# A change to a kernel

A Trainium2 kernel in Tile for eight cores. Each change is traced through the code before it is run; then its result is given, and at the end why.

## The reference

~~~python
import numpy as np
import jax
import jax.numpy as jnp
def _softmax(x, axis=-1):
    return jax.nn.softmax(x, axis=axis)
def _gelu(x):
    return jax.nn.gelu(x, approximate=True)
def _silu(x):
    return jax.nn.silu(x)
def _sigmoid(x):
    return jax.nn.sigmoid(x)
def _layernorm(x, axis=-1, eps=1e-05):
    m = jnp.mean(x, axis=axis, keepdims=True)
    v = jnp.var(x, axis=axis, keepdims=True)
    return (x - m) / jnp.sqrt(v + eps)
def _scatter_add(tgt, idx, src, axis=0):
    return tgt.at[idx].add(src)
def _segment_sum(src, seg, n):
    return jax.ops.segment_sum(src, seg, n)
kernel_name = 'mk_cond_resid_d2_seqx_r2_7f5997'
def setup_float32(seed: int=0):
    np.random.seed(seed)
    _w = jnp.asarray
    def _rec_inputs():
        import jax
        import jax.numpy as jnp
        _rk = jax.random.key(0)
        x = -0.000125 + 0.9999 * jax.random.normal(jax.random.fold_in(_rk, 1), (8, 512, 512), jnp.float32)
        _lenS = 512 - jax.random.randint(jax.random.fold_in(_rk, 7), (8,), 0, max(1, 512 // 4) + 1, jnp.int32)
        _lenS2 = 512 - jax.random.randint(jax.random.fold_in(_rk, 8), (8,), 0, max(1, 512 // 4) + 1, jnp.int32)
        cond_1024 = 0.00513981 + 1.0024 * jax.random.normal(jax.random.fold_in(_rk, 11), (8, 512), jnp.float32)
        return (x, cond_1024)
    x, cond_1024 = _rec_inputs()
    def _L0_cond_setup():
        import jax, jax.numpy as jnp
        import numpy as np
        IN_FEATURES = 512
        OUT_FEATURES = 512
        BATCH = 32
        SEQ = 512
        EPS = 1e-08
        key = jax.random.key(0)
        k1, k2, k3 = jax.random.split(key, 3)
        Efou = jax.random.normal(k1, (BATCH, SEQ, IN_FEATURES), dtype=jnp.float32)
        y = jax.random.normal(k2, (BATCH, IN_FEATURES), dtype=jnp.float32)
        weight = jax.random.normal(k3, (IN_FEATURES, OUT_FEATURES), dtype=jnp.float32)
        return {'Efou': Efou, 'y': y, 'weight': weight}
    _L0_cond_all = _L0_cond_setup()
    _L0_cond_in = {k: v for k, v in _L0_cond_all.items() if k in ('weight',)}
    del _L0_cond_all
    def _L1_cond_setup():
        import jax, jax.numpy as jnp
        import numpy as np
        EPS = 1e-08
        key = jax.random.key(0)
        ks = jax.random.split(key, 8)
        B, S, D, H = (8, 1024, 512, 512)
        scale = 1.0 / np.sqrt(D)
        return {'input_seq': jax.random.normal(ks[0], (B, S, D), dtype=jnp.float32), 'initial_hidden': jax.random.normal(ks[1], (B, H), dtype=jnp.float32), 'W_f': jax.random.normal(ks[2], (H, D), dtype=jnp.float32) * scale, 'b_f': jnp.zeros((H,), dtype=jnp.float32), 'W_i': jax.random.normal(ks[3], (H, D), dtype=jnp.float32) * scale, 'b_i': jnp.zeros((H,), dtype=jnp.float32), 'W_h': jax.random.normal(ks[4], (H, D), dtype=jnp.float32) * scale, 'b_h': jnp.zeros((H,), dtype=jnp.float32)}
    _L1_cond_all = _L1_cond_setup()
    _L1_cond_in = {k: v for k, v in _L1_cond_all.items() if k in ('W_f', 'b_f', 'W_i', 'b_i', 'W_h', 'b_h')}
    del _L1_cond_all
    return {'x': x, 'cond_1024': cond_1024, 'L0_cond_weight': _L0_cond_in['weight'], 'L1_cond_W_f': _L1_cond_in['W_f'], 'L1_cond_b_f': _L1_cond_in['b_f'], 'L1_cond_W_i': _L1_cond_in['W_i'], 'L1_cond_b_i': _L1_cond_in['b_i'], 'L1_cond_W_h': _L1_cond_in['W_h'], 'L1_cond_b_h': _L1_cond_in['b_h']}
def reference_float32(x, cond_1024, L0_cond_weight, L1_cond_W_f, L1_cond_b_f, L1_cond_W_i, L1_cond_b_i, L1_cond_W_h, L1_cond_b_h):
    import jax
    import jax.numpy as jnp
    def _L0_cond_ref(Efou, y, weight):
        import jax, jax.numpy as jnp
        import numpy as np
        IN_FEATURES = 512
        OUT_FEATURES = 512
        BATCH = 32
        SEQ = 512
        EPS = 1e-08
        scale = 1.0 / np.sqrt(np.float32(weight.shape[0]))
        ys = y * scale
        d = jax.lax.rsqrt(jnp.einsum('bi,io->bo', ys * ys, weight * weight) + EPS)
        out = jnp.einsum('bsi,io->bso', Efou * ys[:, None, :], weight) * d[:, None, :]
        return out
    def _L1_cond_ref(input_seq, initial_hidden, W_f, b_f, W_i, b_i, W_h, b_h):
        import jax, jax.numpy as jnp
        import numpy as np
        EPS = 1e-08
        forget_gate = jax.nn.sigmoid(jnp.einsum('bsd,hd->bsh', input_seq, W_f) + b_f)
        input_gate = jax.nn.sigmoid(jnp.einsum('bsd,hd->bsh', input_seq, W_i) + b_i)
        gate_sum = forget_gate + input_gate + EPS
        forget_norm = forget_gate / gate_sum
        input_norm = input_gate / gate_sum
        candidate = jnp.einsum('bsd,hd->bsh', input_seq, W_h) + b_h
        new_info = input_norm * candidate
        log_ret = jnp.log(forget_norm + EPS)
        log_cumprod = jnp.cumsum(log_ret, axis=1)
        B, _, H = log_cumprod.shape
        padded = jnp.concatenate([jnp.zeros((B, 1, H), dtype=log_cumprod.dtype), log_cumprod], axis=1)
        scaling = jnp.exp(log_cumprod[:, -1:, :] - padded[:, :-1, :])
        hidden = jnp.cumsum(scaling * new_info, axis=1)
        hidden = hidden + jnp.exp(log_cumprod) * initial_hidden[:, None, :]
        return hidden
    x = x + _L0_cond_ref(x, cond_1024, L0_cond_weight)
    x = x + _L1_cond_ref(x, cond_1024, L1_cond_W_f, L1_cond_b_f, L1_cond_W_i, L1_cond_b_i, L1_cond_W_h, L1_cond_b_h)
    return x
_drawn_inputs = setup_float32
def setup_float32(seed=0):
    import zlib
    import numpy as np
    out = dict(_drawn_inputs(seed))
    spreads = {'L1_cond_b_f': (0.0, 0.8), 'L1_cond_b_i': (0.0, 0.8), 'L1_cond_b_h': (0.0, 0.8)}
    factors = {'L1_cond_W_f': 6.228, 'L1_cond_W_i': 7.557, 'L1_cond_W_h': 4.47}
    for name, (base, spread) in spreads.items():
        noise = np.random.default_rng([zlib.crc32(name.encode()), seed]).standard_normal(out[name].shape)
        drawn = base * np.exp(spread * noise) if base else spread * noise
        out[name] = jnp.asarray(drawn.astype(out[name].dtype))
    for name, factor in factors.items():
        out[name] = (out[name] * factor).astype(out[name].dtype)
    return out
def setup_inputs():
    return {k: jnp.asarray(v).astype(jnp.bfloat16) for k, v in setup_float32(0).items()}
def reference(**inputs):
    out = reference_float32(**{k: v.astype(jnp.float32) for k, v in inputs.items()})
    return jax.tree.map(lambda v: v.astype(jnp.bfloat16), out)
~~~

## The kernel

This version passes the check below.

~~~python
import math
from concourse import mybir
import concourse.bass as bass
from concourse.libnrt import (
    PhysicalAddress,
    get_dma_mask_from_physical,
    logical_to_physical_core_id,
)
ACT = mybir.ActivationFunctionType
OP = mybir.AluOpType
ET = mybir.EngineType
BF = mybir.dt.bfloat16
F32 = mybir.dt.float32
F16 = mybir.dt.float16
GATES = ("L1_cond_W_f", "L1_cond_W_i", "L1_cond_W_h")
EPS = 1e-8
BIG = 1e23
SCALE = 2.0**-63
P = 128
S = 512
D = 512
HC = 256
NH = D // HC
CORES = 8
DIE = 4
NT = D // P
INV = (2, 3)
FIRST = range(8)
ORDER = (0, 2, 1, 3)
def input_shard_spec():
    b = ("core_a", "core_b", "hbm")
    gate = (("core_a", "core_b"), "hbm")
    return {"x": (b, None, None), "cond_1024": (b, None), **{w: gate for w in GATES}}
def _target(arm):
    base = arm.logical - arm.logical % CORES
    return [
        logical_to_physical_core_id(base + r, arm.node_id_4, trn_type="TRN2")
        for r in range(CORES)
    ]
def _sem(n, rank):
    return 11 + FIRST.index(n) if n in FIRST and rank >= DIE else 3 + n
def _engines(arm, phys, ranks):
    return sum(bin(get_dma_mask_from_physical(phys[r], phys[0])).count("1") for r in ranks)
def kernel(tc, ins, outs):
    nc = tc.nc
    out = outs[0]
    x, cond, W = ins["x"], ins["cond_1024"], ins["L0_cond_weight"]
    gate_w = [ins[w] for w in GATES]
    gate_b = [ins["L1_cond_b_f"], ins["L1_cond_b_i"], ins["L1_cond_b_h"]]
    V, A, G, T = nc.vector, nc.scalar, nc.gpsimd, nc.tensor
    with (
        tc.sbuf_pool(name="sb", bufs=1) as sb,
        tc.tile_pool(name="ps", bufs=1, space=bass.MemoryType.PSUM) as ps,
    ):
        def t(name, shape, dt=BF):
            return sb.tile(shape, dt, name=name)
        def bank(tag, bufs):
            def make(name, shape=(P, 512), dt=F32):
                return ps.tile(list(shape), dt, name=name, tag=tag, bufs=bufs)
            return make
        atile, gtile = bank("a", 4), bank("g", 4)
        crow = t("crow", [NT, P])
        cbn = t("cbn", [P, 3 * NT])
        gn = t("gn", [P, 3, 2 * P])
        xn = t("xn", [P, 4, D])
        wn = t("wn", [P, 4, D])
        xv = x[0].rearrange("(c p) i -> p c i", p=P)
        wv = W.rearrange("(k p) o -> p k o", p=P)
        nc.sync.dma_start(out=xn[:, 0:2], in_=xv[:, 0:2])
        nc.sync.dma_start(out=crow[:], in_=cond.rearrange("u (k q) -> (u k) q", q=P))
        nc.sync.dma_start(out=xn[:, 2:4], in_=xv[:, 2:4])
        nc.sync.dma_start(out=wn[:, 0:1], in_=wv[:, 0:1])
        for g in range(3):
            nc.sync.dma_start(out=gn[:, g], in_=gate_w[g][:, :])
        for ks in (slice(1, 2), slice(2, 4)):
            nc.sync.dma_start(out=wn[:, ks], in_=wv[:, ks])
        for g in range(3):
            nc.sync.dma_start(out=cbn[:, g * NT : (g + 1) * NT], in_=gate_b[g].rearrange("(k q) -> q k", q=P))
        ident = t("ident", [P, P])
        ones = t("ones", [P, 512])
        epsc = t("epsc", [P, 1], F32)
        h0 = t("h0", [P, NT], F32)
        cb = t("cb", [P, 3 * NT], F32)
        nb = t("nb", [P, 3 * NT], F32)
        ys = t("ys", [P, NT], F32)
        mine = [t(f"mine{g}", [P, 2 * P]) for g in range(3)]
        every = [t(f"every{g}", [P, CORES, 2 * P]) for g in range(3)]
        xT = t("xT", [P, 4, S])
        ws = t("ws", [P, 4, D])
        wsq = t("wsq", [P, 4, D])
        dl = t("dl", [P, NT], F32)
        tot = t("tot", [P, 3], F32)
        dd = t("dd", [P, NT], F32)
        x1T = t("x1T", [P, 4, S])
        x1m = t("x1m", [P, 2, S])
        dh0 = t("dh0", [P, NT, P])
        pieces = [(hh, st) for hh in range(NH) for st in range(4)]
        big = [t(f"big{n}", [P, CORES, HC]) for n in range(len(pieces))]
        res = [t(f"res{n}", [P, HC]) for n in range(len(pieces))]
        rT = [t(f"rT{st}", [P, D]) for st in range(4)]
        tri = [t(f"tri{hh}", [P, P]) for hh in range(NH)]
        low = t("low", [P, P])
        pre = [t(f"pre{hh}", [P, 2, S + 1], F32) for hh in range(NH)]
        ep = [t(f"ep{hh}", [P, 2, S]) for hh in range(NH)]
        H = [
            dict(
                ab=t(f"ab{n}", [P, 2, S], BF if n in INV else F32),
                q=t(f"q{n}", [P, S]),
                u=t(f"u{n}", [P, S]),
                w=t(f"w{n}", [P, S], F32),
                sF=t(f"sF{n}", [P, 2, S], F32),
                lgF=t(f"lgF{n}", [P, 2, S], F32),
                pre=pre[n // 2][:, n % 2],
                ar=t(f"ar{n}", [P, S], F32),
                ic=t(f"ic{n}", [P, S]),
                cc=t(f"cc{n}", [P, S]),
                er=t(f"er{n}", [P, S]),
                ep=ep[n // 2][:, n % 2],
                rn=t(f"rn{n}", [P, S]),
            )
            for n in range(NT)
        ]
        with (
            tc.collective(
                replica_groups=[list(range(CORES))],
                shared_outs=[b[:] for b in every + big],
                sems=3 + len(pieces) + len(FIRST) + 1,
            ) as cc,
            tc.manual_schedule(engines={ET.PE, ET.Activation, ET.DVE, ET.Pool}),
        ):
            A.preload_act_table_set("natural_log_exp_and_others")
            G.memset(ident[:], 0.0)
            G.affine_select(out=ident[:], in_=ident[:], compare_op=OP.not_equal, fill=1.0, base=0, pattern=[[-1, P]], channel_multiplier=1)
            V.memset(ones[:], 1.0)
            V.memset(epsc[:], EPS)
            for n in range(NT):
                V.memset(H[n]["pre"][:, 0:1], 0.0)
            V.memset(low[:], SCALE)
            all_k = [ones, low]
            for hh in range(NH):
                G.affine_select(out=tri[hh][:], in_=all_k[hh][:, 0:P], compare_op=OP.is_ge, fill=0.0, base=0, pattern=[[1, P]], channel_multiplier=-1)
            warm = atile("warm")
            def warmup(n):
                for _ in range(n):
                    T.matmul(warm[:], ones[:, 0:P], ones[:], start=True, stop=True)
            xp = [gtile(f"xp{k}", (P, 512), BF) for k in range(4)]
            def x_half(k, cs):
                for c in cs:
                    T.transpose(xp[k][:, c * P : (c + 1) * P], xn[:, c, k * P : (k + 1) * P], ident[:])
            mp = []
            def g_turn(g, make):
                mp.append(make(f"mp{g}", (P, 2 * P), BF))
                for k in range(2):
                    T.transpose(mp[g][:, k * P : (k + 1) * P], gn[:, g, k * P : (k + 1) * P], ident[:])
            def share(g, eng):
                eng(mine[g][:], mp[g][:])
                cc.remote_dma_broadcast_einops(every[g][:], mine[g][:], remote_sem=cc.sems[g], repeat="R p f -> S p R f")
            def scaled(k):
                V.tensor_scalar(ws[:, k], wn[:, k], ys[:, k : k + 1], None, OP.mult)
            warmup(4)
            for k in range(4):
                x_half(k, (0, 1))
            ccp = atile("ccp", (P, NT), BF)
            T.transpose(ccp[:], crow[:], ident[0:NT, 0:NT])
            V.tensor_scalar(ys[:], ccp[:], 1.0 / math.sqrt(D), None, OP.mult)
            V.tensor_copy(h0[:], ccp[:])
            x_half(0, (2, 3))
            V.tensor_copy(xT[:, 0, :], xp[0][:])
            x_half(1, (2, 3))
            g_turn(0, atile)
            share(0, V.tensor_copy)
            for k in (2, 3):
                x_half(k, (2, 3))
            A.activation(ws[:, 0], wn[:, 0], ACT.Identity, scale=ys[:, 0:1])
            V.tensor_copy(xT[:, 1, :], xp[1][:])
            A.copy(xT[:, 2, :], xp[2][:])
            scaled(1)
            A.activation(wsq[:, 1], wn[:, 1], ACT.Square, scale=ys[:, 1:2])
            G.tensor_tensor(wsq[:, 0], ws[:, 0], ws[:, 0], OP.mult)
            x1p = [atile(f"x1p{o}") for o in range(4)]
            def mix(k, o):
                T.matmul(x1p[o][:], ws[:, k, o * P : (o + 1) * P], xT[:, k, :], start=(k == 0), stop=(k == 3))
            for o in range(4):
                mix(0, o)
            g_turn(1, gtile)
            share(1, A.copy)
            A.copy(xT[:, 3, :], xp[3][:])
            for o in range(4):
                mix(1, o)
            for k in (2, 3):
                scaled(k)
            for k in (2, 3):
                V.tensor_tensor(wsq[:, k], ws[:, k], ws[:, k], OP.mult)
            mix(2, 0)
            vps = gtile("vps")
            for q in range(4):
                for v in range(4):
                    T.matmul(vps[:, v : v + 1], wsq[:, q, v * P : (v + 1) * P], ones[:, 0:1], start=(q == 0 and v == 0), stop=(q == 3 and v == 3))
            mix(3, 0)
            for o in (1, 2, 3):
                mix(2, o)
                mix(3, o)
            A.activation(dl[:], vps[:, 0:NT], ACT.Ln, bias=epsc[:])
            A.activation(dd[:], dl[:], ACT.Exp, scale=-0.5)
            for o in (1, 3):
                A.activation(x1m[:, o // 2], x1p[o][:], ACT.Identity, scale=dd[:, o : o + 1])
            for o in (0, 2):
                V.scalar_tensor_tensor(x1T[:, o], x1p[o][:], dd[:, o : o + 1], xT[:, o], OP.mult, OP.add)
            V.tensor_tensor(x1T[:, 1], x1m[:, 0], xT[:, 1], OP.add)
            def gate(p, g, n, ks):
                for k in ks:
                    w = every[g][:, 2 * n + k // 2, (k % 2) * P : (k % 2 + 1) * P]
                    T.matmul(p[:], w, x1T[:, k], start=(k == ORDER[0]), stop=(k == ORDER[-1]))
            def bias(g, n):
                return cb[:, g * NT + n : g * NT + n + 1]
            def sigmoid(p, g, n):
                A.activation(H[n]["ab"][:, g], p[:], ACT.Sigmoid, bias=bias(g, n))
            def sums(n):
                h = H[n]
                V.scalar_tensor_tensor(h["sF"][:, 0], h["ab"][:, 0], EPS, h["ab"][:, 1], OP.add, OP.add)
                V.scalar_tensor_tensor(h["sF"][:, 1], h["sF"][:, 0], EPS, h["ab"][:, 0], OP.mult, OP.add)
            def exps(p, g, n):
                A.activation(H[n]["ab"][:, g], p[:], ACT.Exp, scale=-1.0, bias=nb[:, g * NT + n : g * NT + n + 1])
            def invert(n):
                ab = H[n]["ab"][:]
                V.tensor_scalar(ab, ab, BIG, 1.0, OP.min, OP.add)
            def widen(n):
                V.tensor_scalar(H[n]["u"][:], H[n]["ab"][:, 1], EPS, 1.0, OP.mult, OP.add)
            def product(n):
                V.tensor_tensor(H[n]["q"][:], H[n]["ab"][:, 0], H[n]["u"][:], OP.mult)
            def scale_b(n):
                G.tensor_scalar(H[n]["w"][:], H[n]["ab"][:, 1], 1.0 / EPS, 0.0, OP.mult, OP.add)
            def sum_b(n):
                H[n]["s"] = gtile(f"s{n}")
                T.matmul(H[n]["s"][:], ident[:], H[n]["ab"][:, 1], start=True, stop=False)
            def sum_q(n):
                T.matmul(H[n]["s"][:], ident[:], H[n]["q"][:], start=False, stop=True)
            def sum_F(n):
                G.tensor_tensor(H[n]["sF"][:, 1], H[n]["q"][:], H[n]["w"][:], OP.add)
            def log_s(n):
                A.activation(H[n]["lgF"][:, 0], H[n]["s"][:], ACT.Ln, scale=SCALE, accum_out=tot[:, 0:1] if n == 3 else None)
            def log_F(n):
                A.activation(H[n]["lgF"][:, 1], H[n]["sF"][:, 1], ACT.Ln, scale=EPS * SCALE, accum_out=tot[:, 1:2] if n == 3 else None)
            def logs(n):
                h = H[n]
                A.activation(h["lgF"][:], h["sF"][:], ACT.Ln)
            def prefix(n, lo=0, hi=S):
                h = H[n]
                first = h["pre"][:, lo : lo + 1] if lo else 0.0
                V.tensor_tensor_scan(h["pre"][:, 1 + lo : 1 + hi], h["lgF"][:, 1, lo:hi], h["lgF"][:, 0, lo:hi], first, OP.add, OP.subtract)
            def cand(n):
                h = H[n]
                cp = atile(f"cp{n}")
                gate(cp, 2, n, ORDER)
                return cp
            def cand_dve(n, cp, lo=0, hi=S):
                h = H[n]
                V.scalar_tensor_tensor(h["ic"][:, lo:hi], cp[:, lo:hi], bias(2, n), h["ab"][:, 0 if n in INV else 1, lo:hi], OP.add, OP.mult)
            def cand_act(n, cp, lo=0, hi=S):
                A.activation(H[n]["cc"][:, lo:hi], cp[:, lo:hi], ACT.Identity, bias=bias(2, n))
            def cand_pool(n, lo=0, hi=S):
                h = H[n]
                G.tensor_tensor(h["ic"][:, lo:hi], h["cc"][:, lo:hi], h["ab"][:, 0, lo:hi], OP.mult)
            def argument(n, eng, lo=0, hi=S):
                h = H[n]
                eng.tensor_tensor(h["ar"][:, lo:hi], h["pre"][:, lo:hi], h["lgF"][:, 0, lo:hi], OP.add)
            def decay(n, lo=0, hi=S):
                h = H[n]
                A.activation(h["er"][:, lo:hi], h["ar"][:, lo:hi], ACT.Exp, scale=-1.0, bias=tot[:, 2:3] if n == 3 else h["pre"][:, S : S + 1])
            def weigh(n, lo=0, hi=S):
                h = H[n]
                V.tensor_tensor(h["rn"][:, lo:hi], h["ic"][:, lo:hi], h["er"][:, lo:hi], OP.mult)
            def carry(hh, lo=0, hi=S):
                A.activation(ep[hh][:, :, lo:hi], pre[hh][:, :, 1 + lo : 1 + hi], ACT.Exp)
            ops = {}
            def base(hh, st):
                op = ops[hh, st] = gtile(f"op{hh}{st}", (P, HC))
                for ht in range(2):
                    T.matmul(op[:, ht * P : (ht + 1) * P], x1T[:, 2 * hh + ht, st * P : (st + 1) * P], ident[:], start=(ht == 0), stop=False)
            def carried(hh, st, stop=False):
                op = ops[hh, st]
                for ht in range(2):
                    n = 2 * hh + ht
                    T.matmul(op[:, ht * P : (ht + 1) * P], H[n]["ep"][:, st * P : (st + 1) * P], dh0[:, n], start=False, stop=(stop and ht == 1))
            def head(hh, st):
                base(hh, st)
                carried(hh, st)
            def tail(hh, st, *ks):
                for k in ks or range(st + 1):
                    T.matmul(ops[hh, st][:], (tri[hh] if k == st else all_k[hh])[:, 0:P], rT[k][:, hh * HC : (hh + 1) * HC], start=False, stop=(k == st))
            def place(n):
                hh, st = pieces[n]
                return out[:, st * P : (st + 1) * P, hh * HC : (hh + 1) * HC].rearrange("b p o -> p b o")
            def send(n):
                for arm in tc.SwitchCoreId([ET.Pool], n=512):
                    if arm.logical % CORES == 0:
                        if n == 1:
                            nc.gpsimd.dma_start(out=place(n)[:, 0], in_=res[n][:])
                        continue
                    phys = _target(arm)
                    to = PhysicalAddress.from_phys(phys[0], node_id=arm.node_id_4)
                    rank = arm.logical % CORES
                    cc.remote_dma(
                        big[n][:, rank],
                        res[n][:],
                        remote_sem=cc.sems[_sem(n, rank)],
                        local_sem=cc.sems[-1],
                        pid=to.pnc,
                        routing_id=to.rid,
                        dma_engine_mask=get_dma_mask_from_physical(int(arm) % 128, phys[0]),
                    )
                    if n == len(pieces) - 1:
                        cc.wait_inc(
                            cc.sems[-1],
                            len(pieces) * _engines(arm, phys, [rank]),
                            acquire_for_writing=[r[:] for r in res],
                            block_collective=True,
                        )
            rt = {}
            def banks(hh, *groups):
                for sts in groups:
                    bank = atile(f"rt{hh}{sts[0]}", (P, len(sts), HC), BF)
                    for j, st in enumerate(sts):
                        rt[hh, st] = bank[:, j]
            def turn(hh, *sts):
                for ht in range(2):
                    for st in sts:
                        T.transpose(rt[hh, st][:, ht * P : (ht + 1) * P], H[2 * hh + ht]["rn"][:, st * P : (st + 1) * P], ident[:])
            def turned(hh, st, evac):
                evac(rT[st][:, hh * HC : (hh + 1) * HC], rt[hh, st])
            def piece(hh, st, eng):
                n = 4 * hh + st
                eng(res[n][:], ops[hh, st][:])
                send(n)
            def gates(n, fn):
                gp = [gtile(f"gp{n}{g}") for g in range(2)]
                for g in range(2):
                    gate(gp[g], g, n, ORDER)
                    if fn:
                        fn(gp[g], g, n)
                return gp
            gp = [gtile(f"gp0{g}") for g in range(2)]
            for g in range(2):
                cc.wait_inc(cc.sems[g], 16, acquire=[every[g][:]])
                gate(gp[g], g, 0, ORDER[:1])
            g_turn(2, gtile)
            share(2, V.tensor_copy)
            cc.wait_inc(cc.sems[2], 16, acquire=[every[2][:]])
            V.tensor_tensor(x1T[:, 3], x1m[:, 1], xT[:, 3], OP.add)
            for k in ORDER[1:]:
                for g in range(2):
                    gate(gp[g], g, 0, [k])
            V.tensor_copy(cb[:], cbn[:])
            V.tensor_scalar(nb[:], cbn[:], -1.0, None, OP.mult)
            for n in range(NT):
                V.tensor_scalar(dh0[:, n], ident[:], h0[:, n : n + 1], None, OP.mult)
            A.preload_act_table_set("sigmoid_and_others")
            kept = []
            def keep_warm(n):
                kept.append(gtile(f"keep{len(kept)}"))
                for _ in range(n):
                    T.matmul(kept[-1][:], ones[:, 0:P], ones[:], start=True, stop=True)
            for g in range(2):
                sigmoid(gp[g], g, 0)
            sums(0)
            gates(1, sigmoid)
            sums(1)
            A.preload_act_table_set("natural_log_exp_and_others")
            cps = [cand(0)]
            cand_dve(0, cps[0])
            gp = {n: gates(n, None) for n in INV}
            cps += [cand(n) for n in (1, 2)]
            logs(0)
            logs(1)
            prefix(0)
            argument(0, G)
            prefix(1)
            argument(1, G, 0, P)
            argument(1, G, P, S)
            for n in INV:
                for g in range(2):
                    exps(gp[n][g], g, n)
            one, two, three, four, rest = (0, P), (P, 2 * P), (2 * P, 3 * P), (3 * P, S), (2 * P, S)
            copy = V.tensor_copy
            invert(2)
            scale_b(2)
            widen(2)
            product(2)
            sum_F(2)
            sum_b(2)
            decay(0)
            decay(1, *one)
            cand_dve(1, cps[1])
            for n in range(2):
                weigh(n, *one)
            carry(0, *one)
            banks(0, (0, 1), (2, 3))
            turn(0, 0)
            head(0, 0)
            sum_q(2)
            decay(1, P, S)
            carry(0, P, 3 * P)
            invert(3)
            scale_b(3)
            turned(0, 0, copy)
            tail(0, 0)
            sum_b(3)
            widen(3)
            for n in range(2):
                weigh(n, P, S)
            piece(0, 0, A.copy)
            product(3)
            sum_F(3)
            turn(0, 1, 2, 3)
            for st in (1, 2, 3):
                turned(0, st, copy)
            head(0, 1)
            tail(0, 1)
            sum_q(3)
            log_s(2)
            log_F(2)
            piece(0, 1, A.copy)
            log_s(3)
            prefix(2)
            head(0, 2)
            tail(0, 2)
            cps.append(cand(3))
            base(0, 3)
            tail(0, 3, 0, 1, 2)
            log_F(3)
            argument(2, G, *one)
            piece(0, 2, A.copy)
            carry(0, *four)
            carried(0, 3)
            tail(0, 3, 3)
            G.tensor_tensor(tot[:, 2:3], tot[:, 1:2], tot[:, 0:1], OP.subtract)
            for part in (two, three, four):
                argument(2, G, *part)
            prefix(3, *one)
            argument(3, V, *one)
            for n in (3, 2):
                cand_dve(n, cps[n], *one)
            for n in INV:
                decay(n, *one)
            for n in (3, 2):
                weigh(n, *one)
            piece(0, 3, A.copy)
            carry(1, *one)
            prefix(3, *two)
            argument(3, G, *two)
            banks(1, (0,))
            keep_warm(1)
            turn(1, 0)
            head(1, 0)
            turned(1, 0, copy)
            tail(1, 0)
            cand_act(2, cps[2], P, S)
            cand_pool(2, *two)
            cand_dve(3, cps[3], *two)
            prefix(3, *three)
            argument(3, G, *three)
            for n in INV:
                decay(n, *two)
                weigh(n, *two)
            prefix(3, *four)
            piece(1, 0, A.copy)
            carry(1, *two)
            cand_pool(2, *three)
            cand_pool(2, *four)
            keep_warm(1)
            banks(1, (1,), (2,), (3,))
            turn(1, 1)
            head(1, 1)
            tail(1, 1, 0)
            turned(1, 1, copy)
            cand_dve(3, cps[3], *three)
            tail(1, 1, 1)
            for n in INV:
                decay(n, *three)
            piece(1, 1, A.copy)
            for n in INV:
                weigh(n, *three)
            argument(3, V, *four)
            cand_dve(3, cps[3], *four)
            base(1, 2)
            tail(1, 2, 0, 1)
            turn(1, 2)
            base(1, 3)
            tail(1, 3, 0, 1)
            carry(1, *three)
            turned(1, 2, copy)
            carried(1, 2)
            tail(1, 2, 2)
            tail(1, 3, 2)
            for n in INV:
                decay(n, *four)
                weigh(n, *four)
            piece(1, 2, A.copy)
            carry(1, *four)
            turn(1, 3)
            carried(1, 3)
            turned(1, 3, copy)
            tail(1, 3, 3)
            piece(1, 3, A.copy)
            for arm in tc.SwitchCoreId([ET.Pool, ET.SP], n=512):
                if arm.logical % CORES:
                    continue
                phys = _target(arm)
                for n in range(len(pieces)):
                    view = place(n)
                    if n != 1:
                        nc.sync.dma_start(out=view[:, 0], in_=res[n][:])
                    for ranks in (range(1, DIE), range(DIE, CORES)) if n in FIRST else (range(1, CORES),):
                        lo, hi = ranks[0], ranks[-1] + 1
                        cc.wait_inc(cc.sems[_sem(n, lo)], _engines(arm, phys, ranks), acquire=[big[n][:, lo:hi]])
                        nc.sync.dma_start(out=view[:, lo:hi], in_=big[n][:, lo:hi])
~~~

## The check

Each version is built for the chip and then run in the instruction-level simulator with its race detector on. The run must end, and the outputs must be finite and agree with the reference within bounds. A version can fail by a data race, a semaphore race, a deadlock, NaN or inf, wrong values, a read of memory that it has not written, or a refusal by the build. The simulator fills memory that was never written with NaN and refuses most reads of bytes that still belong to an earlier tile. Tile gives a tile its slot at its first write; tiles of one tag take their slots in the order in which the code first writes them, while other ready work may be reordered; a deadlock over slots is found when the kernel is built.

## Change 1, to the kernel above

~~~diff
--- before.py
+++ after.py
@@ -24,7 +24,7 @@
 CORES = 8
 DIE = 4
 NT = D // P
-INV = (2, 3)
+ON_PE = (2, 3)
 FIRST = range(8)
 ORDER = (0, 2, 1, 3)
 def input_shard_spec():
@@ -98,13 +98,13 @@
         big = [t(f"big{n}", [P, CORES, HC]) for n in range(len(pieces))]
         res = [t(f"res{n}", [P, HC]) for n in range(len(pieces))]
         rT = [t(f"rT{st}", [P, D]) for st in range(4)]
-        tri = [t(f"tri{hh}", [P, P]) for hh in range(NH)]
+        tri = t("tri", [P, P])
         low = t("low", [P, P])
         pre = [t(f"pre{hh}", [P, 2, S + 1], F32) for hh in range(NH)]
         ep = [t(f"ep{hh}", [P, 2, S]) for hh in range(NH)]
         H = [
             dict(
-                ab=t(f"ab{n}", [P, 2, S], BF if n in INV else F32),
+                ab=t(f"ab{n}", [P, 2, S]),
                 q=t(f"q{n}", [P, S]),
                 u=t(f"u{n}", [P, S]),
                 w=t(f"w{n}", [P, S], F32),
@@ -136,9 +136,7 @@
             for n in range(NT):
                 V.memset(H[n]["pre"][:, 0:1], 0.0)
             V.memset(low[:], SCALE)
-            all_k = [ones, low]
-            for hh in range(NH):
-                G.affine_select(out=tri[hh][:], in_=all_k[hh][:, 0:P], compare_op=OP.is_ge, fill=0.0, base=0, pattern=[[1, P]], channel_multiplier=-1)
+            G.affine_select(out=tri[:], in_=low[:], compare_op=OP.is_ge, fill=0.0, base=0, pattern=[[1, P]], channel_multiplier=-1)
             warm = atile("warm")
             def warmup(n):
                 for _ in range(n):
@@ -213,12 +211,6 @@
                     T.matmul(p[:], w, x1T[:, k], start=(k == ORDER[0]), stop=(k == ORDER[-1]))
             def bias(g, n):
                 return cb[:, g * NT + n : g * NT + n + 1]
-            def sigmoid(p, g, n):
-                A.activation(H[n]["ab"][:, g], p[:], ACT.Sigmoid, bias=bias(g, n))
-            def sums(n):
-                h = H[n]
-                V.scalar_tensor_tensor(h["sF"][:, 0], h["ab"][:, 0], EPS, h["ab"][:, 1], OP.add, OP.add)
-                V.scalar_tensor_tensor(h["sF"][:, 1], h["sF"][:, 0], EPS, h["ab"][:, 0], OP.mult, OP.add)
             def exps(p, g, n):
                 A.activation(H[n]["ab"][:, g], p[:], ACT.Exp, scale=-1.0, bias=nb[:, g * NT + n : g * NT + n + 1])
             def invert(n):
@@ -233,17 +225,17 @@
             def sum_b(n):
                 H[n]["s"] = gtile(f"s{n}")
                 T.matmul(H[n]["s"][:], ident[:], H[n]["ab"][:, 1], start=True, stop=False)
+            def add_s(n):
+                H[n]["s"] = H[n]["sF"][:, 0]
+                V.tensor_tensor(H[n]["s"], H[n]["q"][:], H[n]["ab"][:, 1], OP.add)
             def sum_q(n):
                 T.matmul(H[n]["s"][:], ident[:], H[n]["q"][:], start=False, stop=True)
             def sum_F(n):
                 G.tensor_tensor(H[n]["sF"][:, 1], H[n]["q"][:], H[n]["w"][:], OP.add)
             def log_s(n):
-                A.activation(H[n]["lgF"][:, 0], H[n]["s"][:], ACT.Ln, scale=SCALE, accum_out=tot[:, 0:1] if n == 3 else None)
+                A.activation(H[n]["lgF"][:, 0], H[n]["s"] if n not in ON_PE else H[n]["s"][:], ACT.Ln, scale=SCALE, accum_out=tot[:, 0:1] if n == 3 else None)
             def log_F(n):
                 A.activation(H[n]["lgF"][:, 1], H[n]["sF"][:, 1], ACT.Ln, scale=EPS * SCALE, accum_out=tot[:, 1:2] if n == 3 else None)
-            def logs(n):
-                h = H[n]
-                A.activation(h["lgF"][:], h["sF"][:], ACT.Ln)
             def prefix(n, lo=0, hi=S):
                 h = H[n]
                 first = h["pre"][:, lo : lo + 1] if lo else 0.0
@@ -255,7 +247,7 @@
                 return cp
             def cand_dve(n, cp, lo=0, hi=S):
                 h = H[n]
-                V.scalar_tensor_tensor(h["ic"][:, lo:hi], cp[:, lo:hi], bias(2, n), h["ab"][:, 0 if n in INV else 1, lo:hi], OP.add, OP.mult)
+                V.scalar_tensor_tensor(h["ic"][:, lo:hi], cp[:, lo:hi], bias(2, n), h["ab"][:, 0, lo:hi], OP.add, OP.mult)
             def cand_act(n, cp, lo=0, hi=S):
                 A.activation(H[n]["cc"][:, lo:hi], cp[:, lo:hi], ACT.Identity, bias=bias(2, n))
             def cand_pool(n, lo=0, hi=S):
@@ -287,7 +279,7 @@
                 carried(hh, st)
             def tail(hh, st, *ks):
                 for k in ks or range(st + 1):
-                    T.matmul(ops[hh, st][:], (tri[hh] if k == st else all_k[hh])[:, 0:P], rT[k][:, hh * HC : (hh + 1) * HC], start=False, stop=(k == st))
+                    T.matmul(ops[hh, st][:], (tri if k == st else low)[:], rT[k][:, hh * HC : (hh + 1) * HC], start=False, stop=(k == st))
             def place(n):
                 hh, st = pieces[n]
                 return out[:, st * P : (st + 1) * P, hh * HC : (hh + 1) * HC].rearrange("b p o -> p b o")
@@ -354,38 +346,47 @@
             V.tensor_scalar(nb[:], cbn[:], -1.0, None, OP.mult)
             for n in range(NT):
                 V.tensor_scalar(dh0[:, n], ident[:], h0[:, n : n + 1], None, OP.mult)
-            A.preload_act_table_set("sigmoid_and_others")
             kept = []
             def keep_warm(n):
                 kept.append(gtile(f"keep{len(kept)}"))
                 for _ in range(n):
                     T.matmul(kept[-1][:], ones[:, 0:P], ones[:], start=True, stop=True)
             for g in range(2):
-                sigmoid(gp[g], g, 0)
-            sums(0)
-            gates(1, sigmoid)
-            sums(1)
-            A.preload_act_table_set("natural_log_exp_and_others")
-            cps = [cand(0)]
-            cand_dve(0, cps[0])
-            gp = {n: gates(n, None) for n in INV}
-            cps += [cand(n) for n in (1, 2)]
-            logs(0)
-            logs(1)
+                exps(gp[g], g, 0)
+            gates(1, exps)
+            cps = {}
+            def prepare(n):
+                invert(n)
+                scale_b(n)
+                widen(n)
+                product(n)
+                sum_F(n)
+            prepare(0)
+            add_s(0)
+            gp = gates(2, None)
+            cps[0] = cand(0)
+            exps(gp[0], 0, 2)
+            prepare(1)
+            add_s(1)
+            log_s(0)
+            exps(gp[1], 1, 2)
+            log_F(0)
             prefix(0)
             argument(0, G)
+            log_s(1)
+            log_F(1)
+            gates(3, exps)
+            cps[1], cps[2] = cand(1), cand(2)
+            cand_dve(0, cps[0])
             prefix(1)
-            argument(1, G, 0, P)
-            argument(1, G, P, S)
-            for n in INV:
-                for g in range(2):
-                    exps(gp[n][g], g, n)
             one, two, three, four, rest = (0, P), (P, 2 * P), (2 * P, 3 * P), (3 * P, S), (2 * P, S)
             copy = V.tensor_copy
+            argument(1, G, *one)
             invert(2)
-            scale_b(2)
             widen(2)
             product(2)
+            argument(1, G, P, S)
+            scale_b(2)
             sum_F(2)
             sum_b(2)
             decay(0)
@@ -424,7 +425,7 @@
             prefix(2)
             head(0, 2)
             tail(0, 2)
-            cps.append(cand(3))
+            cps[3] = cand(3)
             base(0, 3)
             tail(0, 3, 0, 1, 2)
             log_F(3)
@@ -440,7 +441,7 @@
             argument(3, V, *one)
             for n in (3, 2):
                 cand_dve(n, cps[n], *one)
-            for n in INV:
+            for n in ON_PE:
                 decay(n, *one)
             for n in (3, 2):
                 weigh(n, *one)
@@ -459,7 +460,7 @@
             cand_dve(3, cps[3], *two)
             prefix(3, *three)
             argument(3, G, *three)
-            for n in INV:
+            for n in ON_PE:
                 decay(n, *two)
                 weigh(n, *two)
             prefix(3, *four)
@@ -475,10 +476,10 @@
             turned(1, 1, copy)
             cand_dve(3, cps[3], *three)
             tail(1, 1, 1)
-            for n in INV:
+            for n in ON_PE:
                 decay(n, *three)
             piece(1, 1, A.copy)
-            for n in INV:
+            for n in ON_PE:
                 weigh(n, *three)
             argument(3, V, *four)
             cand_dve(3, cps[3], *four)
@@ -492,7 +493,7 @@
             carried(1, 2)
             tail(1, 2, 2)
             tail(1, 3, 2)
-            for n in INV:
+            for n in ON_PE:
                 decay(n, *four)
                 weigh(n, *four)
             piece(1, 2, A.copy)
~~~

### Trace

1. Diff in order.
 - `INV` becomes `ON_PE`, same value (2, 3).
 - `tri` becomes one [P, P] tile instead of a list of two.
 - `ab{n}` becomes BF for all n (it was F32 for 0 and 1).
 - `all_k` goes; one `affine_select` reads `low`.
 - `sigmoid`, `sums` and `logs` go.
 - `add_s` is new: DVE writes `sF[:, 0]`.
 - `log_s` picks an AP or a tile.
 - `cand_dve` always reads `ab[:, 0]`.
 - `tail` uses `tri` or `low` for both halves.
 - Two table preloads go. The gate section is reordered with `prepare`, `exps` for 0..3, and `cps` as a dict. Tags "g" and "a" each keep their order of first writes.
 - The remaining loops are renamed. No cross-core semaphore is touched.

2. Names. Does any use of `INV`, `all_k`, `tri[hh]`, `sigmoid`, `sums` or `logs` survive? `INV` stood in the `ab` dict, in `cand_dve`, in the `gp = {...}` comprehension, in the `exps` loop and in five late loops (parts one, two, three decay, three weigh, four). All are replaced or removed. `all_k` stood in the `affine_select` loop and in `tail`; both are rewritten. `cps` is read as `cps[0]`, `cps[1]`, `cps[n]` for 2 and 3, and `cps[3] = cand(3)` replaces the append. `gp` is the list from `gates(2, None)`, used as `gp[0]` and `gp[1]`. Nothing dangles.

3. Algebra of halves 0 and 1. With a = 1+exp(-f) and b = 1+exp(-i), forget/sum = b/(a+b+EPS·ab) and input/sum = a/(a+b+EPS·ab).
 - `widen` gives u = 1+EPS·b, `product` q = a·u, `add_s` s = q+b = a+b+EPS·ab. This is the denominator.
 - `scale_b` gives w = b/EPS, and `sum_F` gives q+w. `log_F` takes Ln(EPS·SCALE·(q+w)) = Ln(SCALE·(b+EPS·q)). The reference numerator is b+EPS·s; the difference, EPS·b, is 1e-8 relative.
 - `prefix` adds lgF[1] and subtracts lgF[0], so SCALE cancels.
 - `cand_dve` multiplies by `ab[:, 0]` = a, the numerator of the input share. The old index 1 for n = 0, 1 belonged to the sigmoid form, so the change of index is the matching one.

4. The factor SCALE. `argument` adds lgF[0] = ln s + ln SCALE, so `decay` yields the scaling over s times 2^63. Does half 0 divide it out? `tail` now multiplies by `low` = SCALE when k < st and by `tri`, made from `low`, when k == st, for both halves. 2^-63 is a power of two and exact in bf16. `base` and `carried` use `ident` and `dh0` unscaled, and `ep` is Exp of `pre`, where SCALE has cancelled. The scales agree.

5. Range. Could inf or NaN arise in halves 0 and 1? `invert` clamps at 1e23, then adds 1. u is at most about 1e15, q about 1e38, under the bf16 and fp32 maximum of about 3.4e38. w is at most 1e31. The sum q+b in `sF` stays near 1e38, and times 2^-63 it is about 1e19. Smallest values: s = 2 gives 2^-62, and EPS·1e8·2^-63 gives 2^-63; both are positive. `er` is at most about 2^62. With a = 1e23, s is at least as large, so `ic`·`er` stays near 2^63 times the candidate. Finite throughout.

6. Precision. The F32 `ab` of 0 and 1 becomes bf16, and q is bf16. `add_s` writes F32 from the same bf16 inputs that the PE sums into fp32 PSUM for 2 and 3. The error per step is at most about 2^-9 relative in each operand and uncorrelated over time; it enters numerator and denominator through the same stored b and q, so a share of it cancels. The recurrence forgets quickly, since the gate arguments have a spread near 10. The new rounding has the size of that in the other two heads. The check's bound is not printed, so a small doubt remains.

7. Bytes before reads, along the new section.
 - `nb` is written by DVE before the first `exps`.
 - `exps(gp[g], g, 0)` fills both planes of ab0, `gates(1, exps)` those of ab1.
 - `prepare(0)`: `invert` rewrites ab0 in place over identical ranges, then w, u, q, `sF[:, 1]`; `add_s(0)` writes `sF[:, 0]`.
 - `log_s(0)` and `log_F(0)` come before `prefix(0)`, which comes before `argument(0, G)`.
 - `log_s(1)` and `log_F(1)` follow `prepare(1)` and `add_s(1)`, and precede `prefix(1)` and both `argument(1, ...)` parts.
 - `exps(gp[0], 0, 2)` and `exps(gp[1], 1, 2)` precede `invert(2)`; `gates(3, exps)` precedes `invert(3)`.
 - `cand_dve(0)` follows `invert(0)`; `cand_dve(1)` follows `invert(1)`.
 - `V.memset(low[:], SCALE)` stands before the `affine_select` that reads it.
 Each read has its producer earlier in the code, under the same tile name.

8. Slots of tag "g", four. Before the section: gp00, gp01, with vps (last read by the `dl` activation) and mp2 (last read by `share(2, ...)`) released. gp10 and gp11 take those two. gp20 and gp21 need two more: gp00 and gp01, read by the first two `exps`, earlier in the code. gp30 and gp31 take gp10 and gp11, read by the `exps` inside `gates(1, exps)`, also earlier. Then s2, op00, s3 and op01 take gp20, gp21, gp30 and gp31, all last read by `exps` calls above them. op02 follows after op00's `piece(0, 0, A.copy)`, as printed.

9. Slots of tag "a", four. x1p0..3 are last read before the gate section. cps0, cps1, cps2 and rt00 fill the four. The bank of (2, 3) takes cps0's slot, freed by `cand_dve(0, cps[0])`, and cps3 takes cps1's, freed by `cand_dve(1, cps[1])`; both calls stand earlier. Since every slot wait and every data wait points backwards in the code, and the streams of PE, ScalarE, DVE and Pool keep that code order, no cycle can form.

10. Operand legality. `add_s`: DVE, two SBUF inputs from partition 0, F32 output in SBUF; the Trainium skill's quadrant warning for two SBUF inputs does not bite, since both start in quadrant 0. Pool's `scale_b` and `sum_F` touch SBUF only. `log_s` passes `H[n]["s"]`, already an AP, for 0 and 1. `low[:]` and `tri[:]` are [P, P] bf16 stationaries.

11. Table sets. Do the removed preloads leave a function missing? Sigmoid is no longer used. Exp and Ln share `natural_log_exp_and_others`, preloaded at the start; the Trainium skill, on the ScalarE tables, names that set as holding both. Identity, Square and copy were already issued under that set before the section.

12. Races. Tile makes the semaphores for w, q, sF and lgF among Pool, DVE and ScalarE. Two engines on one PSUM bank meet through a tile's own tracked accesses or where a later tile takes the slot, which has its slot wait. `send`, `cc.wait_inc` and the output loop are untouched, so the semaphore counts stand. Space shrinks with ab0, ab1 and one `tri`.

13. Weighing. No fault was found. The riskiest new access is the scaled accumulation of half 0, closed by `(tri if k == st else low)[:]` paired with `scale=SCALE` in `log_s`; next is the bf16 rounding of heads 0 and 1, which mirrors heads 2 and 3. The forecast is that the version passes, with accuracy the only residual doubt.

Verdict before the run: it passes the check (chance of passing: 91 in 100).

### Result

The version produced NaN or inf.

~~~text
concourse.bass_interp.WorkerFailure: Worker process crashed during simulation: 3 (exit code 1), 5 (exit code 1)
Worker 3 raised bass_rust.NonfiniteError: dt.float32@gp00_322_set:[[512, 128], [1, 512]]_acted has 1 nonfinite elements, 0.00152587890625%
(The other workers' errors are in this exception's `raised`, and on stderr.)
~~~

## Why change 1 failed

Another version passed the same check. Against the failing version:

~~~diff
--- before.py
+++ after.py
@@ -14,8 +14,10 @@
 F16 = mybir.dt.float16
 GATES = ("L1_cond_W_f", "L1_cond_W_i", "L1_cond_W_h")
 EPS = 1e-8
-BIG = 1e23
-SCALE = 2.0**-63
+SHIFT = 101
+UNIT = 2.0**-SHIFT
+BIG = 1e23 * UNIT
+SCALE = 2.0**38
 P = 128
 S = 512
 D = 512
@@ -215,9 +217,9 @@
                 A.activation(H[n]["ab"][:, g], p[:], ACT.Exp, scale=-1.0, bias=nb[:, g * NT + n : g * NT + n + 1])
             def invert(n):
                 ab = H[n]["ab"][:]
-                V.tensor_scalar(ab, ab, BIG, 1.0, OP.min, OP.add)
+                V.tensor_scalar(ab, ab, BIG, UNIT, OP.min, OP.add)
             def widen(n):
-                V.tensor_scalar(H[n]["u"][:], H[n]["ab"][:, 1], EPS, 1.0, OP.mult, OP.add)
+                V.tensor_scalar(H[n]["u"][:], H[n]["ab"][:, 1], EPS / UNIT, 1.0, OP.mult, OP.add)
             def product(n):
                 V.tensor_tensor(H[n]["q"][:], H[n]["ab"][:, 0], H[n]["u"][:], OP.mult)
             def scale_b(n):
@@ -343,7 +345,7 @@
                 for g in range(2):
                     gate(gp[g], g, 0, [k])
             V.tensor_copy(cb[:], cbn[:])
-            V.tensor_scalar(nb[:], cbn[:], -1.0, None, OP.mult)
+            V.tensor_scalar(nb[:], cbn[:], -1.0, -SHIFT * math.log(2.0), OP.mult, OP.add)
             for n in range(NT):
                 V.tensor_scalar(dh0[:, n], ident[:], h0[:, n : n + 1], None, OP.mult)
             kept = []
~~~

The message names `gp00`, so the failing instruction is the first `exps(gp[g], g, 0)`: ScalarE computing `ACT.Exp` with `scale=-1.0` and bias `nb`, which is minus the gate bias. One element of [128, 512], 1 of 65536 = 0.00152587890625%, came out nonfinite. The rule is arithmetic from the code plus the message: an fp32 exponential overflows once its argument passes about 88.7, and the tool checks the result of the activation itself. The clamp `V.tensor_scalar(ab, ab, BIG, 1.0, OP.min, OP.add)` runs only afterwards, so it cannot prevent the report. Worker 5 also crashed; its text is not printed.

The passing kernel has the same `exps`, but only for heads 2 and 3, whose arguments evidently stayed in range for these inputs; heads 0 and 1 used the bounded `ACT.Sigmoid`.

The repair's `-SHIFT * math.log(2.0)` lowers every argument by about 70.0, moving the limit to about 158.7. `UNIT`, `EPS / UNIT`, the smaller `BIG` and `SCALE = 2.0**38` carry the factor: 2^-101 times 2^38 is the old 2^-63. This cures the overflow up to the new limit.

On a chip an overflowed infinity should be cut to 1e23 by the `OP.min` that follows, though no page states min on infinity and this was not run, so only the checker objects.

The trace in hindsight. Step 5 went wrong. It asked whether inf could arise in halves 0 and 1, but began with "`invert` clamps at 1e23, then adds 1" and bounded u, q, w and s from there. It assumed the value reaching the clamp was finite and never bounded the output of `A.activation(H[n]["ab"][:, g], p[:], ACT.Exp, scale=-1.0, ...)`. The diff replaces `ACT.Sigmoid`, bounded for any argument, with this unbounded form on heads 0 and 1. Setting the limit of 88.7 against the gate arguments drawn by `setup_float32`, with `L1_cond_W_f` multiplied by 6.228, would have raised the question; the settled "Finite throughout" was false: the run met a nonfinite element in the first of these activations.

Step 6 even put the spread "near 10" and used it only for rounding; it gave no bound on the tail over 65536 elements per tile. Step 7 checked that both `exps` planes are written, not what they hold. Step 13 therefore left "accuracy the only residual doubt", which was false. Steps 4, 8, 9 and 11 stand.

To carry over. When a change replaces a sigmoid by an explicit Exp followed by a clamp, bound the Exp's own fp32 result over the newly covered inputs, because a nonfinite check on the activation acts before the clamp.
